# A change to a kernel

A Trainium2 kernel in raw Bass. Each change is traced through the code before it is run; then its result is given, and at the end why.

## The inputs

From the reference program:

~~~python
kernel_name = 'mk_xattn_ffn_d2_seqx_r4_e6f02d'
~~~

The reference program's inputs, by name, type and shape:

~~~text
x: float32 [64, 128, 512]
ctx_2048: float32 [64, 128, 512]
L0_ffn_w_up: float32 [1024, 512]
L0_ffn_w_down: float32 [512, 1024]
L1_ffn_workspace: float32 [16, 512]
L1_ffn_compete_w: float32 [16, 512]
L1_ffn_compete_b: float32 [16]
L1_ffn_write_w: float32 [512, 512]
L1_ffn_write_b: float32 [512]
L1_ffn_in_proj_w: float32 [1536, 512]
L1_ffn_in_proj_b: float32 [1536]
L1_ffn_out_proj_w: float32 [512, 512]
L1_ffn_out_proj_b: float32 [512]
L1_ffn_ig_w: float32 [1, 512]
L1_ffn_ig_b: float32 [1]
L1_ffn_norm_pre_w: float32 [512]
L1_ffn_norm_post_w: float32 [512]
~~~

## The kernel

This version passes the check below. Parts that the changes do not touch are left out, as marked.

~~~python
from contextlib import ExitStack
import concourse.bass as bass
from concourse import mybir
F32 = mybir.dt.float32
BF16 = mybir.dt.bfloat16
ALU = mybir.AluOpType
ACT = mybir.ActivationFunctionType
AX = mybir.AxisListType
def at_least(eng, sem, count):
    if isinstance(count, int) and count <= 0:
        return
    assert isinstance(count, int) or count.min_val >= 1
    eng.wait_ge(sem, count)
# ... lines 14 to 16 left out
    def wait_ge(self, sem, count):
        self.eng.wait_ge(sem, count)
        if not isinstance(count, int):
            self.eng.sem_inc(self.passed, 1)
# ... lines 21 to 30 left out
class Step:
    GROUPS, SLOTS = 128, 3
    def __init__(self, turn, k):
        self.turn, self.k = turn, k
    def exists(self, ahead):
        return not isinstance(self.turn, int) or 0 <= self.k + ahead < self.GROUPS
# ... lines 37 to 46 left out
    def pair(self, ahead):
        return self.turn * 3 + (self.k + ahead) // 2
# ... lines 49 to 57 left out
def attention0(nc, x, ctx, ctxT, ident, heads_out):
    B, C, M = x.shape
# ... lines 60 to 67 left out
    NB = Step.SLOTS
    SCALE = float(D) ** -0.5
    assert GROUPS == Step.GROUPS
    with ExitStack() as st:
# ... lines 72 to 83 left out
        stats = sb("stats", [128, 6], F32)
        mean_var = sb("mean_var", [128, NB, 2], F32)
        var_eps = sb("var_eps", [128, 1], F32)
        rstd = sb("rstd", [128, 1], F32)
# ... lines 88 to 102 left out
        x_loaded = [sem(f"x_loaded{i}") for i in range(NB)]
# ... lines 104 to 109 left out
        stats_done, moments_done, pool_chain = sem("stats_done"), sem("moments_done"), sem("pool_chain")
# ... lines 111 to 139 left out
            def step(s):
                if s.half(8) == 0 and s.exists(8):
                    b, i = s.batch(8), s.slot(8)
                    at_least(held, q_split_done, b - (NB - 1))
                    at_least(held, k_split_done, b - (NB - 1))
                    at_least(held, v_done, b - (NB - 1))
                    sp.dma_start(x_in[:, i, :], by_channel(x[b])).then_inc(x_loaded[i], 16)
                    sp.dma_start(c_in[:, i, :], by_channel(ctx[b])).then_inc(c_loaded[i], 16)
                    sp.dma_start(cT_in[:, i, :, :], ctxT[b].rearrange("(t p) c -> p t c", p=128)).then_inc(cT_loaded[i], 16)
                if s.half(4) == 0 and s.exists(4):
                    b, i = s.batch(4), s.slot(4)
                    held.wait_ge(q_split_done, b + 1)
                    held.wait_ge(k_split_done, b + 1)
                    at_least(held, scores_filled, (b - (NB - 1)) * (2 * SCORES))
                    for n, part in enumerate((0, 0, 1, 1, 0, 2)):
                        sp.dma_start(Q[i][n * D:(n + 1) * D, :, :], q_split[:, i, part, :]).then_inc(Q_loaded[i], 16)
                    for n, part in enumerate((0, 1, 0, 1, 2, 0)):
                        sp.dma_start(K[i][n * D:(n + 1) * D, :, :], k_split[:, i, part, :]).then_inc(K_loaded[i], 16)
# ... lines 158 to 213 left out
            def step(s):
                if s.exists(2):
                    g, p = s.group(2), s.half(2)
                    for u in range(2 * G):
                        dve.wait_ge(max_filled, g * (2 * G) + (u + 1))
                        dve.tensor_reduce(neg_max[:, p, 2 * u:2 * u + 2], max_ps[u % 2][:, :, :], AX.X, ALU.max,
                                          negate=True).then_inc(max_taken, 1)
                    dve.wait_ge(max_taken, g * (2 * G) + 2 * G)
                    at_least(dve, max_turned, g - 1)
                    dve.tensor_copy(max_parts[:, p, 0:G * NT], neg_max[:, p, :]).then_inc(max_hi_done, 1)
                    dve.wait_ge(max_hi_done, g + 1)
                    dve.tensor_tensor(max_parts[:, p, G * NT:2 * G * NT], neg_max[:, p, :], max_parts[:, p, 0:G * NT],
                                      ALU.subtract).then_inc(max_parts_done, 1)
                    dve.wait_ge(max_parts_done, g + 1)
                if s.half(7) == 0 and s.exists(7):
                    b, i = s.batch(7), s.slot(7)
                    dve.wait_ge(x_loaded[i], s.lap(7) * 16 + 16)
                    dve.bn_stats(stats[:, :], x_in[:, i, :]).then_inc(stats_done, 1)
                    at_least(dve, q_split_done, b - (NB - 1))
                    held.wait_ge(stats_done, b + 1)
                    dve.bn_aggr(mean_var[:, i, :], stats[:, :]).then_inc(moments_done, 1)
                    dve.wait_ge(moments_done, b + 1)
# ... lines 236 to 312 left out
        self.turn, self.k, self.n = turn, k, n
    def exists(self, back):
        return not isinstance(self.turn, int) or 0 <= self.k - back < self.n
# ... lines 316 to 321 left out
def pipeline(eng, n, depth, body, lead=8, ahead=0):
# ... lines 323 to 347 left out
        step = tmp.enter_context(nc.sbuf_tensor("w_step", [128, 2], F32))
        floor = tmp.enter_context(nc.sbuf_tensor("w_floor", [128, 1], F32))
        half = tmp.enter_context(nc.sbuf_tensor("w_half", [128, 1], F32))
# ... lines 351 to 399 left out
def ternary_ffn(nc, x, heads_out, recips, hadamard, ident, w_upT, w_downT, x_out):
    B, T, C = x.shape
    CK = C // 128
    I = w_upT.shape[1]
# ... lines 404 to 407 left out
    with ExitStack() as st:
# ... lines 409 to 416 left out
        stats, mean_var = sb("stats", [128, 6], F32), sb("mean_var", [128, 8, 2], F32)
        var_eps, rstd = sb("var_eps", [128, 8], F32), sb("rstd", [128, 8], F32)
# ... lines 419 to 441 left out
        x_loaded, o_loaded, r_loaded, sums_loaded, recips_stored = (
            [sem(f"{n}{i}") for i in range(4)] for n in ("x_loaded", "o_loaded", "r_loaded", "sums_loaded", "recips_stored"))
        x2_stored = [sem(f"x2_stored{i}") for i in range(2)]
        (preset, recip_done, scaled_done, x1_done, stats_done, moments_done, eps_done, rstd_done, z_done, za_done, zb_done) = map(
            sem, ("preset", "recip_done", "scaled_done", "x1_done", "stats_done", "moments_done", "eps_done", "rstd_done", "z_done", "za_done", "zb_done"))
# ... lines 447 to 481 left out
            def step(t):
                if t.exists(-2):
                    load_rows(t, -2)
                if t.exists(-4):
                    load_sums(t, -4)
                if t.exists(-3):
                    store_recips(t, -3)
                if t.exists(6):
                    b, i = t.batch(6), t.slot(6, 2)
                    held.wait_ge(x2_done, b + 1)
                    sp.dma_start(x_out[b], x2[:, i, :]).then_inc(x2_stored[i], 16)
# ... lines 493 to 751 left out
def causal_attention(nc, x, ctx, ctxT, ident, after, causal_cols, x_out):
    B, T, C = x.shape
    H, D = 16, 32
    G = 128 // D
    CK = C // 128
    SCALE = float(D) ** -0.5
    EPS = 1e-5
    with ExitStack() as st:
# ... lines 760 to 765 left out
        stats, mean_var = sb("stats", [128, 6], F32), sb("mean_var", [128, 2, 2], F32)
        var_eps, rstd, neg_half = sb("var_eps", [128, 1], F32), sb("rstd", [128, 2], F32), sb("neg_half", [128, 1], F32)
# ... lines 768 to 788 left out
        x_loaded = [sem(f"x_loaded{i}") for i in range(2)]
# ... lines 790 to 792 left out
        preset, stats_done, moments_done, eps_done, rstd_done, z_done = map(
# ... lines 794 to 809 left out
            def step(t):
                if t.exists(0):
                    b, j = t.batch(0), t.slot(0, 8)
                    at_least(held, x3_done, b - 7)
                    at_least(held, moments_done, b - 1)
                    sp.dma_start(x_in[:, j, :], x[b]).then_inc(x_loaded[t.slot(0, 2)], 16)
                    b, i = t.batch(0), t.slot(0, 2)
                    at_least(held, s_filled, (b - 1) * CK)
                    for h in range(G):
                        sp.dma_start(KD[i][h * D:(h + 1) * D, :, h, :],
                                     ctxT[b].rearrange("(c r) k -> r c k", r=128)[h * D:(h + 1) * D]).then_inc(k_loaded[i], 16)
                if t.exists(1):
                    b, i = t.batch(1), t.slot(1, 4)
                    at_least(held, oT_filled, b - 3)
                    sp.dma_start(V[i][:, :], ctx[b]).then_inc(v_loaded[i], 16)
                if t.exists(4):
                    b, i = t.batch(4), t.slot(4, 2)
                    held.wait_ge(x3_done, b + 1)
                    sp.dma_start(x_out[b], x3[:, i, :]).then_inc(x3_stored[i], 16)
# ... lines 829 to 839 left out
            def step(t):
                if t.exists(4):
                    b, i, j = t.batch(4), t.slot(4, 2), t.slot(4, 4)
                    held.wait_ge(o_sum_done, b + 1)
                    pool.tensor_tensor(o_norm[:, :].rearrange("p (h d) -> p h d", d=D), o_sum[:, i].rearrange("p (h d) -> p h d", d=D),
                                       recip[:, j].unsqueeze(2).to_broadcast([128, H, D]), ALU.mult).then_inc(o_norm_done, 1)
                    held.wait_ge(o_norm_done, b + 1)
                    at_least(held, x3_stored[i], t.lap(4, 2) * 16)
                    pool.tensor_tensor(x3[:, i, :], o_norm[:, :], x_in[:, t.slot(4, 8), :], ALU.add).then_inc(x3_done, 1)
                    held.wait_ge(x3_done, b + 1)
                if t.exists(0):
                    b, i = t.batch(0), t.slot(0, 2)
                    held.wait_ge(moments_done, b + 1)
                    pool.tensor_scalar(var_eps[:, :], mean_var[:, i, 1:2], 1.0, EPS, ALU.mult, ALU.add).then_inc(eps_done, 1)
                    held.wait_ge(eps_done, b + 1)
                    at_least(held, z_done, b - 1)
                    pool.tensor_tensor(rstd[:, i:i + 1], var_eps[:, :], neg_half[:, :], ALU.pow).then_inc(rstd_done, 1)
                    held.wait_ge(rstd_done, b + 1)
            pipeline(pool, B, 5, step)
        @block.vector
        def _(dve):
# ... lines 861 to 865 left out
            def step(t):
                for c in range(CK):
                    if t.exists(2):
# ... lines 869 to 874 left out
                        dve.tensor_scalar(bias[:, i, c * G:(c + 1) * G], neg_max[:, i, c * G:(c + 1) * G], cols[:, 0:1], SCALE,
                                          ALU.min, ALU.mult).then_inc(bias_done, 1)
                    if t.exists(4) and c == 0:
                        b, i, j = t.batch(4), t.slot(4, 2), t.slot(4, 4)
                        dve.wait_ge(masked_done, b + 1)
                        dve.scalar_tensor_tensor(total[:, j, :], masked[:, j, :], cols[:, 2:3], sums[:, j, :], ALU.mult, ALU.add).then_inc(total_done, 1)
# ... lines 881 to 892 left out
                    if t.exists(3) and c == 2:
# ... lines 894 to 897 left out
                        dve.tensor_tensor(masked_v[:, :].rearrange("p (h d) -> p h d", d=D), bank_a[:, :, :].rearrange("p c (g d) -> p (c g) d", d=D),
                                          masked[:, j].unsqueeze(2).to_broadcast([128, H, D]), ALU.mult).then_inc(masked_v_done, 1)
                    if t.exists(1) and c == 0:
                        b, i, j = t.batch(1), t.slot(1, 2), t.slot(1, 8)
                        dve.wait_ge(rstd_done, b + 1)
                        at_least(dve, qT_filled, b - 1)
                        dve.tensor_scalar(z[:, i, :], x_in[:, j, :], mean_var[:, i, 0:1], rstd[:, i:i + 1], ALU.subtract, ALU.mult).then_inc(z_done, 1)
                    if t.exists(0) and c == 1:
                        b, i, j = t.batch(0), t.slot(0, 2), t.slot(0, 8)
                        dve.wait_ge(x_loaded[i], t.lap(0, 2) * 16 + 16)
                        dve.bn_stats(stats[:, :], x_in[:, j, :]).then_inc(stats_done, 1)
                        at_least(held, z_done, b - 1)
                        held.wait_ge(stats_done, b + 1)
                        dve.bn_aggr(mean_var[:, i, :], stats[:, :]).then_inc(moments_done, 1)
            pipeline(dve, B, 5, step)
        @block.tensor
        def _(pe):
# ... lines 915 to 917 left out
            def step(t):
# ... lines 919 to 946 left out
                if t.exists(1):
                    b, i = t.batch(1), t.slot(1, 2)
                    pe.wait_ge(z_done, b + 1)
# ... lines 950 to 969 left out
        def _(act):
            act.wait_ge(const_in, 48)
            def step(t):
                for c in range(CK):
                    if t.exists(3) and c % 2 == 1:
                        b, i = t.batch(3), t.slot(3, 2)
                        act.wait_ge(pT_filled, b * CK + c + 1)
                        act.activation(PT[i][:, c * G:(c + 1) * G, :], pT_ps[1][:, :, :], ACT.Copy).then_inc(pT_odd_done, 1)
                    if t.exists(1) and c == CK - 1:
# ... lines 979 to 981 left out
                        act.activation(qT[i][:, :, :], bank_a[:, :, :], ACT.Copy).then_inc(qT_done, 1)
# ... lines 983 to 995 left out
                if t.exists(3):
# ... lines 997 to 999 left out
                    act.activation(oT[:, i], bank_b[:, :, :], ACT.Copy).then_inc(oT_done, 1)
            pipeline(act, B, 5, step)
class Unit:
    UNITS = 16
    def __init__(self, q, k, back):
        self.q, self.k = q, k - back
    def exists(self):
        return not isinstance(self.q, int) or 0 <= self.k < self.UNITS
    def n(self):
        return self.q * 4 + self.k
    def pair(self):
        return self.k % 2
    def second(self):
        return self.k % 4 >= 2
    def turn(self):
        return self.q + self.k // 4
    def eight(self):
# ... lines 1017 to 1028 stand in the diff
    S, K, H = 16, 4, 8
    D = C // H
    CK = C // 128
    NB = 8
# ... lines 1033 to 1035 left out
    with ExitStack() as st:
# ... lines 1037 to 1050 left out
        X = [sb(f"X{i}", [128, NB, C]) for i in range(2)]
# ... lines 1052 to 1054 left out
        stats, moments = sb("stats", [128, NB, 6]), sb("moments", [128, NB, 2])
        var_eps, rstd = sb("var_eps", [128, NB]), sb("rstd", [128, NB])
# ... lines 1057 to 1073 left out
        A = sb("A", [128, CK, NB, CK, 2 * S])
# ... lines 1075 to 1082 left out
        F = [ps(f"F{i}", [128, 512]) for i in range(3)]
        SC = [ps(f"SC{i}", [128, 512]) for i in range(2)]
# ... lines 1085 to 1087 left out
        x_loaded = [sem(f"x_loaded{i}") for i in range(2)]
# ... lines 1089 to 1091 left out
        (xT_filled, xT_done, x_sq_done, x_ms_done, x_r_done, lt_filled, lt_done, l_filled, lr_done, lg_filled, lg_done) = map(
            sem, ("xT_filled", "xT_done", "x_sq_done", "x_ms_done", "x_r_done", "lt_filled", "lt_done", "l_filled", "lr_done",
# ... lines 1094 to 1097 left out
        (ws_sq_done, ws_ms_done, ws_r_done, ws_done, ws_base_done, wsT_filled, wsT_done, kv_filled, kd_done, vd_done, bias_filled,
         bias_done, a_filled, a_done) = map(
            sem, ("ws_sq_done", "ws_ms_done", "ws_r_done", "ws_done", "ws_base_done", "wsT_filled", "wsT_done", "kv_filled",
                  "kd_done", "vd_done", "bias_filled", "bias_done", "a_filled", "a_done"))
# ... lines 1102 to 1106 left out
        stats_done, moments_done, eps_done, rstd_done, z_done = map(sem, ("stats_done", "moments_done", "eps_done", "rstd_done", "z_done"))
        z_part_done, z_square_done = sem("z_part_done"), sem("z_square_done")
        sp_passed, pool_passed, dve_passed = sem("sp_passed"), sem("pool_passed"), sem("dve_passed")
        block = st.enter_context(nc.Block())
        USES = ([(xT_done, NB, i) for i in range(NB)] + [(lt_done, 1, 0), (lr_done, 1, 0), (lg_done, 1, 0), (wT_done, 1, 0)]
                + [(g_done, 2, i) for i in range(2)] + [(gT_done, 2, i) for i in range(2)]
                + [(ws_sum_done, 1, 0), (wsT_done, 1, 0), (kd_done, 1, 0), (vd_done, 2, 1)]
                + [(a_done, 2 * CK, i) for i in (0, 1, 4, 5)])
        (U_XT, U_LT, U_L, U_LG, U_WT, U_G, U_GT, U_WR, U_WST, U_K, U_V, U_A) = (0, 8, 9, 10, 11, 12, 14, 16, 17, 18, 19, 20)
        assert len(USES) % 3 == 0
        def bank(pe, u, use):
            if use >= 3:
                s, per, i = USES[use - 3]
                at_least(pe, s, u.n() * per + (i + 1))
            else:
                s, per, i = USES[use - 3 + len(USES)]
                at_least(pe, s, (u.n() - 1) * per + (i + 1))
            return F[use % 3]
        @block.sync
        def _(sp):
# ... lines 1127 to 1135 left out
            for i in range(2):
                for b in range(NB):
                    sp.dma_start(X[i][:, b, :], x[i * NB + b]).then_inc(x_loaded[i], 16)
            for dst, src in ((write_sb, write_wT), (wk_sb, wkT), (wv_sb, wvT), (wq_sb, wq), (wo_sb, out_wT)):
                sp.dma_start(dst[:, :, :], src.rearrange("(c p) n -> p c n", p=128)).then_inc(big_in, 16)
# ... lines 1141 to 1147 stand in the diff
                        sp.dma_start(x_first[:, b % 2, :], x[u.eight() * NB + b]).then_inc(x_first_loaded[b % 2], 16)
                    load_first(0)
                    load_first(1)
                    for b in range(NB):
                        held.wait_ge(out_ready, u.eight() * NB + (b + 1))
                        sp.dma_start(x_out[u.eight() * NB + b], out_sb[:, b % 2, :]).then_inc(out_stored[b % 2], 16)
                        if b + 2 < NB:
                            load_first(b + 2)
                        if not isinstance(u.q, int):
                            sp.dma_start(X[i][:, b, :], x[(u.eight() + 2) * NB + b]).then_inc(x_loaded[i], 16)
# ... lines 1158 to 1161 left out
        def _(pool):
# ... lines 1163 to 1169 left out
            def rms(sq, ms, r, ms_done, r_done, count, cols):
                pool.tensor_scalar(ms, sq, 1.0 / C, EPS, ALU.mult, ALU.add).then_inc(ms_done, 1)
# ... lines 1172 to 1178 stand in the diff
                    pool.tensor_scalar(var_eps[:, :], moments[:, :, 1], 1.0, NORM_EPS, ALU.mult, ALU.add).then_inc(eps_done, 1)
                    held.wait_ge(eps_done, e + 1)
                    at_least(held, z_done, e * NB)
                    pool.tensor_tensor(rstd[:, :], var_eps[:, :], neg_half[:, :], ALU.pow).then_inc(rstd_done, 1)
                    held.wait_ge(rstd_done, e + 1)
                    n = f.n()
                    at_least(held, x_ms_done, n)
                    pool.tensor_tensor(z_part[:, :], moments[:, :, 1], rstd[:, :], ALU.mult).then_inc(z_part_done, 1)
                    held.wait_ge(z_part_done, e + 1)
                    pool.tensor_tensor(z_square[:, :], z_part[:, :], rstd[:, :], ALU.mult).then_inc(z_square_done, 1)
                    held.wait_ge(z_square_done, e + 1)
                    at_least(held, lr_done, n)
                    pool.tensor_scalar(x_ms[:, :], z_square[:, :], 1.0, EPS, ALU.mult, ALU.add).then_inc(x_ms_done, 1)
                    held.wait_ge(x_ms_done, n + 1)
                    pool.tensor_tensor(x_r[:, :], x_ms[:, :], neg_half[:, :], ALU.pow).then_inc(x_r_done, 1)
                    held.wait_ge(x_r_done, n + 1)
                if f.exists() and f.second():
                    n = f.n()
# ... lines 1197 to 1203 stand in the diff
                        at_least(held, attT_filled, (n - 1) * 2 + (half + 1))
# ... lines 1205 to 1214 stand in the diff
                    if f.exists() and b == 5:
# ... lines 1216 to 1218 left out
                    if f.exists() and b == 6:
                        n = f.n()
                        held.wait_ge(ws_done, n + 1)
                        pool.tensor_tensor(ws_base[f.pair()][:, :], ws[f.pair()][:, :], write_b_row[:, :], ALU.add).then_inc(ws_base_done, 1)
                        held.wait_ge(ws_base_done, n + 1)
                if u.exists():
                    finish(u, NB - 1)
                    if u.second():
                        add_first(u, NB - 1)
            def add_bias(u, b):
                i, n = u.pair(), u.n()
                if b == 0:
                    at_least(held, gT_done, n * 2 + 2)
                    at_least(held, xT_done, n * NB + NB)
                    if u.second():
                        held.wait_ge(x_sq_done, u.eight() * NB + NB)
                    held.wait_ge(g_done, n * 2 + 2)
                pool.tensor_tensor(X[i][:, b, :], X[i][:, b, :], out_b_row[:, :], ALU.add).then_inc(x_biased, 1)
                held.wait_ge(x_biased, n * NB + (b + 1))
            def add_first(u, b):
                m = u.eight() * NB + b
                held.wait_ge(final_done, u.n() * NB + (b + 1))
                held.wait_ge(x_first_loaded[b % 2], (u.eight() * (NB // 2) + (b // 2 + 1)) * 16)
                pool.tensor_tensor(out_sb[:, b % 2, :], out_sb[:, b % 2, :], x_first[:, b % 2, :], ALU.add).then_inc(out_ready, 1)
                held.wait_ge(out_ready, m + 1)
            def finish(u, b):
# ... lines 1245 to 1248 left out
                if u.second() and b >= 1:
# ... lines 1250 to 1253 left out
        def _(dve):
            dve.wait_ge(small_in, 16 * (7 + 2 * NB))
            dve.wait_ge(preset, 7)
            dve.tensor_tensor(cw[:, :, 0:S], cw_in[:, :, :], pre_col[:, :].unsqueeze(2).to_broadcast([128, CK, S]), ALU.mult).then_inc(const_ready, 1)
            dve.tensor_tensor(ws_first[:, :], ws_in[:, :], write_b_row[:, :], ALU.add).then_inc(const_ready, 1)
            dve.tensor_copy(bq_wide[:, :, :], bias_cols[:, 0].unsqueeze(2).to_broadcast([128, CK, 128])).then_inc(const_ready, 1)
# ... lines 1260 to 1266 stand in the diff
                def softmax(half):
# ... lines 1268 to 1272 left out
                    dve.tensor_tensor(sc[:, half, :], SC[half][:, :], s_bias[:, half * 4:half * 4 + 4].rearrange("p b c s -> p (b c s)"),
                                      ALU.add).then_inc(sc_done, 1)
                    dve.wait_ge(sc_done, n * 2 + (half + 1))
                    dve.tensor_reduce(sc_max[:, half, :], h4(sc), AX.X, ALU.max).then_inc(sc_max_done, 1)
                    dve.wait_ge(sc_max_done, n * 2 + (half + 1))
                    dve.tensor_tensor(h4(sc), h4(sc), wide(sc_max), ALU.subtract).then_inc(sc_sub_done, 1)
                def softmax_sum(half):
                    n = u.n()
                    dve.wait_ge(sc_exp_done, n * 2 + (half + 1))
                    dve.tensor_reduce(sc_sum[:, half, :], sc_exp[:, half].rearrange("p (h s) -> p h s", s=S), AX.X, ALU.add).then_inc(sc_sum_done, 1)
# ... lines 1283 to 1285 left out
                def residual(b):
                    m = u.n() * NB + b
                    dve.wait_ge(x_biased, m + 1)
                    dve.wait_ge(xb_filled, m + 1)
                    dve.wait_ge(final_done, m) if not (isinstance(m, int) and m == 0) else None
                    dve.tensor_tensor(y[:, b % 2, :], xb_ps[b % 2][:, :], X[u.pair()][:, b, :], ALU.add).then_inc(y_done, 1)
                def final(b):
                    m = u.n() * NB + b
                    dve.wait_ge(y_r_done, m + 1)
                    if u.second():
                        at_least(dve, out_stored[b % 2], u_stores(u) * 64 + (b // 2 * 16 + 16))
                        dst = out_sb[:, b % 2, :]
                    else:
                        dst = X[u.pair()][:, b, :]
# ... lines 1300 to 1322 stand in the diff
                    softmax_sum(1)
                if f.exists():
# ... lines 1325 to 1327 left out
                    dve.tensor_tensor(lr[:, :, :].rearrange("p (q j) s -> p j q s", j=2),
                                      F[U_L % 3][:, 0:256].rearrange("p (j q s) -> p j q s", j=2, q=4)[:, :, :, 0:S],
                                      x_r[:, :].rearrange("p (q j) -> p j q", j=2).unsqueeze(3).to_broadcast([128, 2, 4, S]),
                                      ALU.mult).then_inc(lr_done, 1)
                if u.exists():
                    residual(0)
                if f.exists():
                    n = f.n()
                    held.wait_ge(lg_filled, n + 1)
                    dve.tensor_scalar(lg[:, 0:128], F[U_LG % 3][:, 0:128], cb_col[:, :], None, ALU.add).then_inc(lg_done, 1)
# ... lines 1338 to 1347 left out
                    dve.scalar_tensor_tensor(w_raw[:, :], e_top[:, :], 1.0, is_top[:, :], ALU.mult, ALU.mult, accum_out=w_sum[:, :]).then_inc(top_chain, 1)
# ... lines 1349 to 1351 left out
                    dve.tensor_scalar(w_top[:, :], w_raw[:, :], w_inv[:, :], None, ALU.mult).then_inc(w_top_done, 1)
# ... lines 1353 to 1355 left out
                if f.exists():
                    dve.wait_ge(wT_filled, f.n() + 1)
                    dve.tensor_copy(WT[:, :, 0:S], F[U_WT % 3][:, 0:128].rearrange("p (b s) -> p b s", s=S)).then_inc(wT_done, 1)
# ... lines 1359 to 1363 left out
                if f.exists():
                    for i in range(2):
# ... lines 1366 to 1368 left out
                        dve.tensor_copy(gT[:, :, i * 4:i * 4 + 4, :],
                                        F[(U_GT + i) % 3][:, :].rearrange("p (c b s) -> p c b s", c=CK, b=4)[:, :, :, 0:S]).then_inc(gT_done, 1)
# ... lines 1371 to 1373 left out
                if f.exists():
# ... lines 1375 to 1380 left out
                    dve.tensor_tensor(ws_sum[:, :], F[U_WR % 3][:, :], base[:, :], ALU.add).then_inc(ws_sum_done, 1)
                if u.exists():
                    final(4)
                    residual(5)
                if f.exists():
# ... lines 1386 to 1390 left out
                    dve.scalar_tensor_tensor(ws[f.pair()][:, :], ws_sum[:, :], ws_r[:, :], post_row[:, :], ALU.mult, ALU.mult).then_inc(ws_done, 1)
# ... lines 1392 to 1397 stand in the diff
                    at_least(dve, a_filled, n * 2 * CK)
# ... lines 1399 to 1406 stand in the diff
                    for h in range(2):
# ... lines 1408 to 1420 stand in the diff
                    pe.wait_ge(vd_done, u.n() * 2 + 2)
                    for p in range(CK):
                        last = pe.matmul(vo_ps[p * 32:(p + 1) * 32, :], vd[u.pair()][:, p, b].rearrange("p h s -> p (h s)"), wo_sb[:, p, :],
                                         start=True, stop=True)
                    last.then_inc(vo_filled, 1)
                def mix(b):
                    m = u.n() * NB + b
                    pe.wait_ge(vo_done, m + 1)
                    pe.wait_ge(attT_done, u.n() * 2 + (b // 4 + 1))
                    at_least(pe, y_done, m - 1)
                    pe.matmul(xb_ps[b % 2][:, :], attT[b // 4][:, b % 4, :], VO[b % 2][:, :], start=True, stop=True).then_inc(xb_filled, 1)
                def project(use, w_sb):
                    ft = bank(pe, f, use)
# ... lines 1434 to 1438 left out
                if u.exists():
# ... lines 1440 to 1450 stand in the diff
                    if f.second():
                        pe.wait_ge(final_done, (n - 1) * NB)
                    for b in range(NB):
                        if not f.second():
                            pe.wait_ge(z_done, f.eight() * NB + (b + 1))
                        ft = bank(pe, f, U_XT + b)
                        for c in range(CK):
                            last = pe.transpose(ft[:, c * 128:(c + 1) * 128], X[i][:, b, c * 128:(c + 1) * 128], identf[:, :])
                        last.then_inc(xT_filled, 1)
                if u.exists():
                    value_out(0)
# ... lines 1462 to 1482 left out
                if u.exists():
                    value_out(1)
                    mix(0)
                if f.exists():
                    ft = bank(pe, f, U_LG)
                    pe.wait_ge(lr_done, n + 1)
                    pe.transpose(ft[:, 0:128], lr[:, :, :].rearrange("p b s -> p (b s)"), identf[:, :]).then_inc(lg_filled, 1)
# ... lines 1490 to 1502 stand in the diff
                        ft = bank(pe, f, U_G + half)
                        for b in range(4):
# ... lines 1505 to 1511 stand in the diff
                        ft = bank(pe, f, U_GT + half)
# ... lines 1513 to 1516 left out
                if u.exists():
                    value_out(5)
                    mix(4)
                if f.exists():
                    if isinstance(n, int) and n == 0:
                        pe.wait_ge(big_in, 16 * 5)
                    ft = bank(pe, f, U_WR)
# ... lines 1524 to 1527 left out
                if u.exists():
# ... lines 1529 to 1534 stand in the diff
                    for c in range(CK):
# ... lines 1536 to 1548 stand in the diff
                    at_least(pe, y_done, (n - 1) * NB + NB - 1)
                    for p in range(CK):
                        for h in range(2):
                            r = slice(h * D, (h + 1) * D)
                            last = pe.matmul((vo_ps, xb_ps[0])[h][:, p * 128:(p + 1) * 128], bq_wide[r, p, :],
                                             kd[r, p].rearrange("p b s -> p (b s)"), start=True, stop=True)
                    last.then_inc(bias_filled, 2)
                    at_least(pe, attT_done, (n - 1) * 2 + 2)
                    for c in range(CK):
                        pair = SC if c % 2 else [bank(pe, f, U_A + c + h) for h in range(2)]
                        if c == 3:
                            pe.wait_ge(a_done, n * 2 * CK + 4)
                        for p in range(CK):
                            for h in range(2):
                                r = slice(h * D, (h + 1) * D)
                                last = pe.matmul(pair[h][:, p * 128:(p + 1) * 128], wq_sb[r, p, c * 128:(c + 1) * 128],
                                                 kd[r, p].rearrange("p b s -> p (b s)"), start=True, stop=True)
                        last.then_inc(a_filled, 2)
            units(pe, step)
# ... lines 1568 to 1574 stand in the diff
                    at_least(act, xb_filled, m - 1)
                    act.activation(VO[b % 2][:, :], vo_ps[:, :], ACT.Copy).then_inc(vo_done, 1)
                def squares(b):
                    m = u.n() * NB + b
                    act.wait_ge(y_done, m + 1)
                    at_least(act, y_sq_done, m)
                    at_least(act, y_ms_done, m - 1)
                    act.activation(junk[:, :], y[:, b % 2, :], ACT.Square, accum_out=y_sq[:, b % 2:b % 2 + 1]).then_inc(y_sq_done, 1)
                if f.exists() and f.second():
                    n, i, m = f.n(), f.pair(), f.eight() * NB
                    at_least(act, x_ms_done, n)
                    at_least(act, ws_sq_done, n)
                    for b in range(NB):
                        act.wait_ge(final_done, (n - 2) * NB + (b + 1))
                        at_least(act, x_sq_done, m + b) if b > 0 else None
                        act.activation(junk2[:, :], X[i][:, b, :], ACT.Square, accum_out=x_sq[:, b:b + 1]).then_inc(x_sq_done, 1)
                if f.exists():
                    n, i = f.n(), f.pair()
                    for b in range(NB):
# ... lines 1594 to 1596 left out
                        act.activation(XT[i][:, :, b, :], F[(U_XT + b) % 3][:, :].rearrange("p (c t) -> p c t", c=CK), ACT.Copy).then_inc(xT_done, 1)
# ... lines 1598 to 1609 left out
                if f.exists():
                    act.wait_ge(lt_filled, n + 1)
                    at_least(act, l_filled, n)
                    act.activation(lt[:, :], F[U_LT % 3][:, 0:256], ACT.Copy).then_inc(lt_done, 1)
                if u.exists():
                    for half in range(2):
                        act.wait_ge(attT_filled, u.n() * 2 + (half + 1))
                        at_least(act, xb_filled, (u.n() - 1) * NB + (half * 4 + 4))
                        act.activation(attT[half][:, :, :], SC[half][:, :].rearrange("p (b t) -> p b t", b=4), ACT.Copy).then_inc(attT_done, 1)
                    values(1)
                    squares(0)
                    values(2)
                if f.exists():
                    act.wait_ge(top_chain, n * 6 + 2)
# ... lines 1624 to 1641 stand in the diff
                    at_least(act, ws_ms_done, n)
                    at_least(act, ws_sq_done, n)
                    if f.second():
                        act.wait_ge(x_sq_done, f.eight() * NB + NB)
# ... lines 1646 to 1653 stand in the diff
                    act.activation(wsT[:, :, :], F[U_WST % 3][:, :].rearrange("p (c r) -> p c r", c=CK), ACT.Copy).then_inc(wsT_done, 1)
                if u.exists():
                    squares(6)
                    squares(7)
                if f.exists():
                    act.wait_ge(bias_filled, n * 2 + 2)
                    at_least(act, sc_done, n * 2)
                    for h in range(2):
                        act.activation(s_bias[:, :, :, h * S:(h + 1) * S].rearrange("p b c s -> p c b s"),
                                       (vo_ps, xb_ps[0])[h][:, :].rearrange("p (c b s) -> p c b s", c=CK, b=NB), ACT.Copy).then_inc(bias_done, 1)
                    for c in range(CK):
                        act.wait_ge(a_filled, n * 2 * CK + (2 * c + 2))
                        if c == 0:
                            at_least(act, sc_filled, n * 2)
                        for h in range(2):
                            act.activation(A[:, c, :, :, h * S:(h + 1) * S].rearrange("p b c s -> p c b s"),
                                           (SC[h] if c % 2 else F[(U_A + c + h) % 3])[:, :].rearrange("p (c b s) -> p c b s", c=CK, b=NB), ACT.Copy).then_inc(a_done, 1)
            units(act, step)
def decoder(nc, x, ctx, ctxT, ident, hadamard, after, causal_cols, w_upT, w_downT, workspace, compete_wT, compete_b,
            write_wT, write_b, wq, wkT, wvT, in_proj_cols, out_wT, out_b, pre_cols, norm_post, out):
    B, T, C = x.shape
# ... lines 1675 to 1680 left out
    causal_attention(nc, x2, ctx, ctxT, ident, after, causal_cols, x3)
    workspace_ffn(nc, x3, ident, workspace, compete_wT, compete_b, write_wT, write_b, wq, wkT, wvT, in_proj_cols,
                  out_wT, out_b, pre_cols, norm_post, out)
def kernel(**inputs):
# ... lines 1685 to 1690 left out
    B, T, C = x.shape
    in_w = a["L1_ffn_in_proj_w"]
    F = _np.float32
# ... lines 1694 to 1720 left out
~~~

## The check

Each version is built for the chip and then run in the instruction-level simulator with its race detector on. The run must end, and the outputs must be finite and agree with the reference within bounds. A version can fail by a data race, a semaphore race, a deadlock, NaN or inf, wrong values, a read of memory that it has not written, or a refusal by the build. The simulator fills memory that was never written with NaN and refuses most reads of bytes that still belong to an earlier tile. The race detector takes semaphore waits and drains, with what follows from them, as order. Queue order serves between TensorE's matmuls and transposes, except in the row-tile case below; on another engine it does not order a compute instruction's write after an earlier compute instruction's read, whatever the distance. It also counts as data races, when nothing orders them, two engines on one PSUM bank and 32-partition quadrant, reads included; two matmuls from different row tiles of one tiling mode into one bank and quadrant; and two Pool instructions in which different Q7 cores both read or both write the same 16 partitions, the cores being counted from each operand's start partition. A wait on an engine's compute instruction covers its earlier compute instructions. Most reads of SBUF or PSUM bytes last written under another tensor's name are refused, padding included.

## Change 1, to the kernel above

~~~diff
--- before.py
+++ after.py
@@ -1017,12 +1017,12 @@
         return self.turn() * 2 + self.pair()
 def units(eng, body):
     for k in range(2):
-        body(Unit(0, k, 0), Unit(0, k, 1))
+        body(Unit(0, k, 0), Unit(0, k, 1), Unit(0, k, -1))
     with eng.Fori(0, 3) as q:
         for k in range(2, 6):
-            body(Unit(q, k, 0), Unit(q, k, 1))
+            body(Unit(q, k, 0), Unit(q, k, 1), Unit(q, k, -1))
     for k in range(14, 17):
-        body(Unit(0, k, 0), Unit(0, k, 1))
+        body(Unit(0, k, 0), Unit(0, k, 1), Unit(0, k, -1))
 def workspace_ffn(nc, x, ident, workspace, compete_wT, compete_b, write_wT, write_b, wq, wkT, wvT, in_proj_cols,
                   out_wT, out_b, pre_cols, norm_post, x_out):
     B, T, C = x.shape
@@ -1141,7 +1141,7 @@
             held = Held(sp, sp_passed)
             for i in range(2):
                 sp.sem_inc(out_stored[i], 16)
-            def step(f, u):
+            def step(f, u, after):
                 if u.exists() and u.second():
                     i = u.pair()
                     def load_first(b):
@@ -1172,7 +1172,7 @@
                 held.wait_ge(ms_done, count)
                 pool.tensor_tensor(r, ms, neg_half[:, 0:cols], ALU.pow).then_inc(r_done, 1)
                 held.wait_ge(r_done, count)
-            def step(f, u):
+            def step(f, u, after):
                 if f.exists() and not f.second():
                     e = f.eight()
                     held.wait_ge(moments_done, e * NB + NB)
@@ -1197,7 +1197,10 @@
                     held.wait_ge(x_sq_done, f.eight() * NB + NB)
                     at_least(held, lr_done, n)
                     rms(x_sq[:, :], x_ms[:, :], x_r[:, :], x_ms_done, x_r_done, n + 1, NB)
-                if u.exists():
+                early = NB - 2 if f.exists() and f.second() else 0
+                if u.exists():
+                    for b in range(early):
+                        add_bias(u, b)
                     for half in range(2):
                         n = u.n()
                         held.wait_ge(sc_inv_done, n * 2 + (half + 1))
@@ -1205,10 +1208,10 @@
                         pool.tensor_tensor(att[:, half].rearrange("p (h s) -> p h s", s=S), sc_exp[:, half].rearrange("p (h s) -> p h s", s=S),
                                            sc_inv[:, half].unsqueeze(2).to_broadcast([128, 32, S]), ALU.mult).then_inc(att_done, 1)
                         held.wait_ge(att_done, n * 2 + (half + 1))
-                    add_bias(u, 0)
-                    add_bias(u, 1)
+                    add_bias(u, early)
+                    add_bias(u, early + 1)
                 for b in range(NB):
-                    if u.exists() and b >= 2:
+                    if u.exists() and early + 2 <= b:
                         add_bias(u, b)
                     if u.exists() and b >= 1:
                         finish(u, b - 1)
@@ -1260,7 +1263,18 @@
             dve.wait_ge(const_ready, 3)
             held = Held(dve, dve_passed)
             LINKS = 6
-            def step(f, u):
+            def moments_of(f):
+                e = f.eight()
+                dve.wait_ge(x_loaded[f.pair()], f.turn() * 128 + 128)
+                at_least(dve, z_done, e * NB)
+                at_least(dve, x_ms_done, f.n())
+                for b in range(NB):
+                    dve.bn_stats(stats[:, b, :], X[f.pair()][:, b, :]).then_inc(stats_done, 1)
+                for b in range(NB):
+                    held.wait_ge(stats_done, e * NB + (b + 1))
+                    dve.bn_aggr(moments[:, b, :], stats[:, b, :]).then_inc(moments_done, 1)
+            moments_of(Unit(0, 0, 0))
+            def step(f, u, after):
                 def link(k, ins):
                     ins.then_inc(top_chain, 1)
                     dve.wait_ge(top_chain, f.n() * LINKS + k)
@@ -1300,23 +1314,18 @@
                     dve.scalar_tensor_tensor(dst, y[:, b % 2, :], y_r[:, b % 2:b % 2 + 1], post_row[:, :], ALU.mult, ALU.mult).then_inc(final_done, 1)
                 def u_stores(u):
                     return u.turn() * 2 + u.pair()
+                def normalise(batches):
+                    dve.wait_ge(rstd_done, f.eight() + 1)
+                    for b in batches:
+                        dve.tensor_scalar(X[f.pair()][:, b, :], X[f.pair()][:, b, :], moments[:, b, 0:1], rstd[:, b:b + 1],
+                                          ALU.subtract, ALU.mult).then_inc(z_done, 1)
                 first = f.exists() and not f.second()
                 if first:
-                    e = f.eight()
-                    dve.wait_ge(x_loaded[f.pair()], f.turn() * 128 + 128)
-                    at_least(dve, z_done, e * NB)
-                    for b in range(NB):
-                        dve.bn_stats(stats[:, b, :], X[f.pair()][:, b, :]).then_inc(stats_done, 1)
-                    for b in range(NB):
-                        held.wait_ge(stats_done, e * NB + (b + 1))
-                        dve.bn_aggr(moments[:, b, :], stats[:, b, :]).then_inc(moments_done, 1)
+                    normalise(range(0, NB // 2))
                 if u.exists():
                     softmax(0)
                 if first:
-                    dve.wait_ge(rstd_done, e + 1)
-                    for b in range(NB):
-                        dve.tensor_scalar(X[f.pair()][:, b, :], X[f.pair()][:, b, :], moments[:, b, 0:1], rstd[:, b:b + 1],
-                                          ALU.subtract, ALU.mult).then_inc(z_done, 1)
+                    normalise(range(NB // 2, NB))
                 if u.exists():
                     softmax(1)
                     softmax_sum(0)
@@ -1392,6 +1401,8 @@
                 if u.exists():
                     final(5)
                     residual(6)
+                    final(6)
+                    residual(7)
                 if f.exists():
                     n = f.n()
                     dve.wait_ge(kv_filled, n * 2 + 1)
@@ -1399,8 +1410,7 @@
                     dve.tensor_tensor(kd[:, :, :, :], F[U_K % 3][:, :].rearrange("p (c b s) -> p c b s", c=CK, s=S),
                                       bias_cols[:, 1].unsqueeze(2).unsqueeze(3).to_broadcast([128, CK, NB, S]), ALU.add).then_inc(kd_done, 1)
                 if u.exists():
-                    final(6)
-                    residual(7)
+                    final(7)
                 if f.exists():
                     dve.wait_ge(kv_filled, n * 2 + 2)
                     at_least(dve, vo_filled, (n - 1) * NB)
@@ -1408,13 +1418,13 @@
                         r = slice(h * D, (h + 1) * D)
                         dve.tensor_tensor(vd[f.pair()][r, :, :, h, :], F[U_V % 3][r, :].rearrange("p (c b s) -> p c b s", c=CK, s=S),
                                           bias_cols[r, 2].unsqueeze(2).unsqueeze(3).to_broadcast([D, CK, NB, S]), ALU.add).then_inc(vd_done, 1)
-                if u.exists():
-                    final(7)
+                if after.exists() and not after.second():
+                    moments_of(after)
             units(dve, step)
         @block.tensor
         def _(pe):
             pe.wait_ge(const_ready, 3)
-            def step(f, u):
+            def step(f, u, after):
                 def value_out(b):
                     m = u.n() * NB + b
                     at_least(pe, vo_done, m)
@@ -1440,11 +1450,11 @@
                     n, i = u.n(), u.pair()
                     for half in range(2):
                         at_least(pe, attT_done, (n - 1) * 2 + (half + 1))
-                        pe.wait_ge(a_done, n * 2 * CK + 2 * CK)
-                        for b in range(half * 4, half * 4 + 4):
-                            for c in range(CK):
+                        for c in range(CK):
+                            pe.wait_ge(a_done, n * 2 * CK + 2 * c + 2)
+                            for b in range(half * 4, half * 4 + 4):
                                 last = pe.matmul(SC[half][:, b % 4 * 128:(b % 4 + 1) * 128], XT[i][:, c, b, :],
-                                                 A[:, c, b].rearrange("p c s -> p (c s)"), start=(c == 0), stop=(c == CK - 1))
+                                                 A[:, c, b].rearrange("p c s -> p (c s)"), start=(c == 0 and b % 4 == 0), stop=(c == CK - 1))
                         last.then_inc(sc_filled, 1)
                 if f.exists():
                     n, i = f.n(), f.pair()
@@ -1490,13 +1500,14 @@
                 if u.exists():
                     value_out(2)
                     mix(1)
+                    value_out(3)
+                    mix(2)
                 if f.exists():
                     ft = bank(pe, f, U_WT)
                     pe.wait_ge(w_top_done, n * 2 + 2)
                     pe.transpose(ft[:, 0:128], w_top[:, :], identf[:, :]).then_inc(wT_filled, 1)
                 if u.exists():
-                    value_out(3)
-                    mix(2)
+                    value_out(4)
                 if f.exists():
                     pe.wait_ge(wT_done, n + 1)
                     for half in range(2):
@@ -1505,7 +1516,6 @@
                             last = pe.matmul(ft[b * 32:(b + 1) * 32, :], WT[:, half * 4 + b, :], X[i][:, half * 4 + b, :], start=True, stop=True)
                         last.then_inc(g_filled, 1)
                 if u.exists():
-                    value_out(4)
                     mix(3)
                 if f.exists():
                     for half in range(2):
@@ -1529,6 +1539,7 @@
                     value_out(6)
                     mix(5)
                     value_out(7)
+                    mix(6)
                 if f.exists():
                     ft = bank(pe, f, U_WST)
                     pe.wait_ge(ws_done, n + 1)
@@ -1536,13 +1547,10 @@
                         last = pe.transpose(ft[:, c * 128:(c + 1) * 128], ws[i][:, c * 128:(c + 1) * 128], identf[:, :])
                     last.then_inc(wsT_filled, 1)
                 if u.exists():
-                    mix(6)
+                    mix(7)
                 if f.exists():
                     pe.wait_ge(wsT_done, n + 1)
                     project(U_K, wk_sb)
-                if u.exists():
-                    mix(7)
-                if f.exists():
                     project(U_V, wv_sb)
                     pe.wait_ge(kd_done, n + 1)
                     at_least(pe, vo_done, (n - 1) * NB + NB)
@@ -1568,7 +1576,7 @@
         @block.scalar
         def _(act):
             act.wait_ge(small_in, 16 * (7 + 2 * NB))
-            def step(f, u):
+            def step(f, u, after):
                 def values(b):
                     m = u.n() * NB + b
                     act.wait_ge(vo_filled, m + 1)
@@ -1624,18 +1632,18 @@
                     at_least(act, top_chain, (n - 1) * 6 + 6)
                     act.activation(e_top[:, :], lg[:, 0:128], ACT.Exp, bias=neg_top[:, :]).then_inc(e_top_done, 1)
                 if u.exists():
+                    values(3)
                     squares(1)
-                    values(3)
-                    squares(2)
+                    values(4)
                 if f.exists():
                     for half in range(2):
                         act.wait_ge(g_filled, n * 2 + (half + 1))
                         at_least(act, gT_filled, (n - 1) * 2 + (half + 1))
                         act.activation(g[:, half, :], F[(U_G + half) % 3][:, :], ACT.Copy).then_inc(g_done, 1)
                 if u.exists():
-                    values(4)
+                    squares(2)
+                    values(5)
                     squares(3)
-                    values(5)
                     squares(4)
                 if f.exists():
                     act.wait_ge(ws_sum_done, n + 1)
@@ -1646,8 +1654,8 @@
                     act.activation(junk2[:, :], ws_sum[:, :], ACT.Square, accum_out=ws_sq[:, :]).then_inc(ws_sq_done, 1)
                 if u.exists():
                     values(6)
+                    values(7)
                     squares(5)
-                    values(7)
                 if f.exists():
                     act.wait_ge(wsT_filled, n + 1)
                     at_least(act, kv_filled, n * 2)
~~~

### Trace

1. Hunks in order.
- `units`: `body` receives a third unit, `after`, which is k+1.
- Sync: signature only.
- Pool: `early` is 6 if `f` is a second pass, else 0. `add_bias` on X[i] moves ahead of `att`; x_biased is touched.
- DVE: `moments_of` (stats, moments, x_loaded, z_done, x_ms_done) runs once before the steps and then at the end of a step. `normalise` is split around `softmax(0)`. `final(6)`, `residual(7)` and `final(7)` move up.
- PE scores: the loops become c outer and b inner. The wait becomes `n * 2 * CK + 2 * c + 2`, and start is set only at c=0, b%4=0. Banks SC[0] and SC[1], buffer A, semaphores a_done and sc_filled.
- PE: value_out(3), (4) and mix(2), (6), (7) move up.
- ACT: values(3), (4), (5), (7) and squares(1), (2), (3), (5) are reordered.

2. Units and `after`. Step k=0 has f=0, u=-1, after=1. In the loop, k=2..5 gives after=3,4,5,6, of which 4 and 5 are first passes. In the tail, k=14 gives unit 15, a second pass, and k=15 and k=16 give units outside UNITS=16. Units 0, 1, 4, 5, 8, 9, 12, 13 therefore each get moments once, unit 0 from the call before the steps.

3. Does `moments_of` overwrite moments while Pool still reads them? For unit 1 at the end of step 0 it waits x_ms_done >= 1 and z_done >= 8. Pool's `z_part` read of moments precedes its x_ms increment, and the DVE's own reads end with z_done. For unit 4 (q=0, k=3) the values are x_ms_done >= 4, z_done >= 16 and x_loaded[0] >= 256. Step 3's second-pass `rms` supplies the fourth x_ms_done. The load of X[0] follows out_ready of unit 2, whose `final(7)` now stands before `moments_of(after)` on the same queue. No circle there.

4. `early` at step 2: f=2 is a second pass and u=1. add_bias(u, 0..5) runs, then 6 and 7 after `att`, and the loop condition `8 <= b` never holds. That makes eight increments of x_biased in order. The waits gT_done, xT_done and g_done for unit 1 belong to step 1. When u is itself second, x_sq_done is waited for too. X[u.pair()] is not X[f.pair()], so the new f work is untouched.

5. Are the accumulation bits of the score group right? SC[half] is one 2 KiB bank with four column ranges of 128. At c=0, b%4=0 start=True clears the bits of the whole bank in all four quadrants, since the output covers 128 partitions. b%4=1..3 at c=0 then find clear bits and overwrite; c=1..3 find them set and add. This is the idiom the Trainium skill's PSUM page allows: `first_mm` on the first matmul only, with disjoint columns. The start flags are sound.

6. Does the reduced a_done wait cover the A operand? ACT writes A[:, c] for h=0 and h=1 with one a_done each, so n*8 + 2c + 2 means A[:, 0..c] is complete. The read of A is covered at every c.

7. Did the removed wait `a_done, n * 2 * CK + 2 * CK` guard anything else? The A products use `pair = SC if c % 2 else [bank(...)]`. For unit 0, PE's c=1 writes SC[0] and SC[1]. Its c=3 writes them again behind `pe.wait_ge(a_done, n * 2 * CK + 4)`, and that wait exists because ACT reads SC for c=1. ACT then reads `(SC[h] if c % 2 else ...)` for c=3: SC[0] brings a_done to 7 and SC[1] brings it to 8.

8. Walk the end of step 0 into step 1. PE issues the c=3 products into SC[0] and SC[1], then increments a_filled to 8. Next it enters step 1, where u is unit 0 with n=0. Score half 0 has `at_least(pe, attT_done, -1)`, which emits nothing. At c=0 it waits a_done >= 2. PE already waited for 4 in step 0, so this passes at once. It then writes SC[0][:, 0:128] with start=True, and the other three ranges after it. ACT can only begin its SC[0] read for c=3 once a_filled reaches 8, and first it must finish c=2. Nothing PE waits on follows that read; a_done >= 8 comes only at the score loop's c=3, after twelve matmuls into SC[0].

9. Could another wait stand between? Lines 1434 to 1438 are not printed; they close `project`, and the score block comes right after as the first printed unit work of the step. For n=1 the extra wait is attT_done >= 1, from unit 0's attention, which says nothing of unit 1's A copies. XT and A were written before a_done reached 2. No printed line orders ACT's c=3 read of SC[0] before PE's write. Half 1 is safe: half 0's c=3 wait for 8 precedes it.

10. The consequence is a PE write and an ACT read on the same bank, bytes and quadrants, unordered. The Trainium skill's PSUM page treats such simultaneous access as a bank collision and asks for a semaphore per bank and quadrant. If PE lands first, A's last chunk is also built from scores, so wrong values would follow.

11. Might a deadlock come earlier? PE and ACT reach step 1's start regardless: step 0 has no u work, and unit 0's moments are taken beforehand. In later moves, value_out(3) needs values(2). mix(2) needs vo_done 3 and y_done 1. values(4) needs mix(2) and value_out(4), both ahead of the g products. values(5) needs mix(3), which stands behind g_filled only. final(6) needs squares(6), which follows the wsT copy, and that needs ws_done, issued earlier on DVE. mix(7) needs values(7) and y_done through residual(5). The printed lines show no circle; several residual positions are left out.

12. Weighing: the missing order on SC[0] exists on every schedule and is met at the first scores, unit 0 in step 1. Wrong values are only its result. The forecast is a data race between PE's c=0 score matmul and ACT's c=3 copy out of SC[0].

Verdict before the run: it fails with a data race (chance of passing: 4 in 100).

### Result

The version failed with a data race.

~~~text
PsumBankConflict: PSUM bank conflict (core 0): Activation READ(d_SC0) and the earlier PE WRITE(d_SC0) both use PSUM bank 3, partitions 0-31, and nothing orders them: the earlier instruction is PE instruction #13912 and engine Activation is only synchronized with PE instructions through #13910.
Prior Instruction I-16387 :  PE Matmult out=[dt.float32@d_SC0_set+128:[[512, 128], [1, 128]]] in=[dt.float32@d_A_set+128:[[4096, 128], [1, 128]], dt.float32@d_XT0_set+128:[[4096, 128], [1, 128]]] start_tensor_calc=False stop_tensor_calc=False tile_size=(128, 128) tile_position=(0, 0) 
Current Instruction I-19074 : ACT Activation wait:S[d_a_filled]>=8 out=[dt.float32@d_A_set+3072:[[4096, 128], [32, 4], [128, 8], [1, 16]]] in=[dt.float32@d_SC0_set:[[512, 128], [1, 512]], 0, 1, 0] func=ActivationFunctionType.Copy  update:S[d_a_done]++1
~~~

## Why change 1 failed

Another version passed the same check. Against the failing version:

~~~diff
--- before.py
+++ after.py
@@ -1111,7 +1111,7 @@
         USES = ([(xT_done, NB, i) for i in range(NB)] + [(lt_done, 1, 0), (lr_done, 1, 0), (lg_done, 1, 0), (wT_done, 1, 0)]
                 + [(g_done, 2, i) for i in range(2)] + [(gT_done, 2, i) for i in range(2)]
                 + [(ws_sum_done, 1, 0), (wsT_done, 1, 0), (kd_done, 1, 0), (vd_done, 2, 1)]
-                + [(a_done, 2 * CK, i) for i in (0, 1, 4, 5)])
+                + [(a_done, 2 * CK, i) for i in (2, 3, 6, 7)])
         (U_XT, U_LT, U_L, U_LG, U_WT, U_G, U_GT, U_WR, U_WST, U_K, U_V, U_A) = (0, 8, 9, 10, 11, 12, 14, 16, 17, 18, 19, 20)
         assert len(USES) % 3 == 0
         def bank(pe, u, use):
@@ -1451,10 +1451,10 @@
                     for half in range(2):
                         at_least(pe, attT_done, (n - 1) * 2 + (half + 1))
                         for c in range(CK):
-                            pe.wait_ge(a_done, n * 2 * CK + 2 * c + 2)
+                            pe.wait_ge(a_done, n * 2 * CK + (8 if c == 3 else 6))
                             for b in range(half * 4, half * 4 + 4):
                                 last = pe.matmul(SC[half][:, b % 4 * 128:(b % 4 + 1) * 128], XT[i][:, c, b, :],
-                                                 A[:, c, b].rearrange("p c s -> p (c s)"), start=(c == 0 and b % 4 == 0), stop=(c == CK - 1))
+                                                 A[:, c, b].rearrange("p c s -> p (c s)"), start=(c == 0 and b % 4 == 0), stop=(c == CK - 1 and b % 4 == 3))
                         last.then_inc(sc_filled, 1)
                 if f.exists():
                     n, i = f.n(), f.pair()
@@ -1563,9 +1563,9 @@
                     last.then_inc(bias_filled, 2)
                     at_least(pe, attT_done, (n - 1) * 2 + 2)
                     for c in range(CK):
-                        pair = SC if c % 2 else [bank(pe, f, U_A + c + h) for h in range(2)]
-                        if c == 3:
-                            pe.wait_ge(a_done, n * 2 * CK + 4)
+                        pair = [bank(pe, f, U_A + c - 1 + h) for h in range(2)] if c % 2 else SC
+                        if c == 2:
+                            pe.wait_ge(a_done, n * 2 * CK + 2)
                         for p in range(CK):
                             for h in range(2):
                                 r = slice(h * D, (h + 1) * D)
@@ -1675,7 +1675,7 @@
                             at_least(act, sc_filled, n * 2)
                         for h in range(2):
                             act.activation(A[:, c, :, :, h * S:(h + 1) * S].rearrange("p b c s -> p c b s"),
-                                           (SC[h] if c % 2 else F[(U_A + c + h) % 3])[:, :].rearrange("p (c b s) -> p c b s", c=CK, b=NB), ACT.Copy).then_inc(a_done, 1)
+                                           (F[(U_A + c - 1 + h) % 3] if c % 2 else SC[h])[:, :].rearrange("p (c b s) -> p c b s", c=CK, b=NB), ACT.Copy).then_inc(a_done, 1)
             units(act, step)
 def decoder(nc, x, ctx, ctxT, ident, hadamard, after, causal_cols, w_upT, w_downT, workspace, compete_wT, compete_b,
             write_wT, write_b, wq, wkT, wvT, in_proj_cols, out_wT, out_b, pre_cols, norm_post, out):
~~~

The score loop now waits `a_done, n * 2 * CK + 2 * c + 2` per chunk, which orders reads of A but no longer the reuse of SC. In the failing version the products of c=3 go to SC, and ACT copies SC[0] into A behind `a_filled` >= 8, then counts `a_done` to 7. For unit 0 the c=0 score matmuls need only `a_done` >= 2, already passed through the wait for 4; `attT_done` gives no wait at -1.

The message names this pair. The output A+3072 is c=3, h=0 (chunk stride 1024). The PE write at SC0+128 reads A+128, so c=0, b=1. Nothing orders them. The passing kernel was protected by `pe.wait_ge(a_done, n * 2 * CK + 2 * CK)`, that is 8, before each half.

The repair cures it. Even chunks use SC and odd ones F, so SC's last reader is c=2, counts 5 and 6, and scores wait for 6, then 8 at c=3. The wait of 2 before c=2 guards SC's first reuse, and `USES` indices 2, 3, 6, 7 guard F at counts 3, 4, 7, 8.

The PSUM skill page decides it: two engines on one bank and quadrant must be ordered by a semaphore. Overlap on a chip raises a collision, and an early PE write would also corrupt A; that is not run.

The trace in hindsight. Step 8 decided it, with step 7's counts; the message's pair is the one it walked. Step 9, "XT and A were written before a_done reached 2", is false: 2 covers only A[:, 0], and all of A is complete at 8. Step 11, "mix(3), which stands behind g_filled only", is false: mix(3) also waits `vo_done` >= 4, `attT_done` >= 1 and `y_done` >= 2 for unit 0, while values(5) waits `vo_filled` >= 6 too. Neither touches the finding. Step 11's doubt about a circle rested partly on left-out residual positions; the repaired version keeps those moves and ran to its end in the simulator. The same pass agrees with steps 3 and 4, and with step 5 on the start flags.

To carry over. When one wait for a full count is split into smaller per-chunk waits, list every buffer the full count released, including PSUM banks that the same instructions are about to overwrite, and recount each bank's last reader against the new first wait.
